# A change to a kernel

A Trainium2 kernel in raw Bass. Each change is traced through the code before it is run; then its result is given, and at the end why.

## The inputs

From the reference program:

~~~python
kernel_name = 'mk_dlrm_tower_d1_rec_r8_702ea5'
~~~

The reference program's inputs, by name, type and shape:

~~~text
r_dense_x: float32 [2048, 128]
ids: int32 [2048, 26]
tbl_0: float32 [1250, 128]
tbl_1: float32 [12500, 128]
tbl_2: float32 [1250, 128]
tbl_3: float32 [125000, 128]
tbl_4: float32 [1250, 128]
tbl_5: float32 [1250, 128]
tbl_6: float32 [1000, 128]
tbl_7: float32 [1000, 128]
tbl_8: float32 [12500, 128]
tbl_9: float32 [1000, 128]
tbl_10: float32 [1000, 128]
tbl_11: float32 [1000, 128]
tbl_12: float32 [1000, 128]
tbl_13: float32 [1250, 128]
tbl_14: float32 [12500, 128]
tbl_15: float32 [1000, 128]
tbl_16: float32 [1000, 128]
tbl_17: float32 [12500, 128]
tbl_18: float32 [12500, 128]
tbl_19: float32 [1000, 128]
tbl_20: float32 [12500, 128]
tbl_21: float32 [1250, 128]
tbl_22: float32 [1000, 128]
tbl_23: float32 [1250, 128]
tbl_24: float32 [1250, 128]
tbl_25: float32 [12500, 128]
W_top1: float32 [479, 512]
b_top1: float32 [512]
W_top2: float32 [512, 256]
b_top2: float32 [256]
W_top3: float32 [256, 1]
~~~

## The kernel

This version passes the check below. Parts that the changes do not touch are left out, as marked.

~~~python
from contextlib import ExitStack
import concourse.bass as bass
from concourse import mybir
# ... lines 4 to 9 stand in the diff
NF = F + 1
H1, H2 = 512, 256
P = 128
TILE = P
# ... lines 14 to 20 stand in the diff
KB = 1
UNIT = 2
UNITS = NOH // UNIT
FILLS = KT // KB
BUFS = 4
GATHERED = tuple(f for f in range(F) if f not in OH_FIELDS)
NG = len(GATHERED)
NV = NG + 1
SLOT_OF = (F,) + GATHERED + OH_FIELDS
QF = 4
QUADS = [range(a, min(NV, a + QF)) for a in range(0, NV, QF)]
NQ = len(QUADS)
assert NOH % UNIT == 0 and KT % KB == 0
S4, SM, HALF_P = 4, 2, 64
GROUPS = TILE // S4
BANKG = 8
GBANKS = GROUPS // BANKG
GCOLS = SM * NF
DQ, DB = 4, 3
LAST_D = DQ * DB + 1
LAST_N = NF // DB
KZ = DQ * NF + LAST_N
ROW_J = NF + LAST_D
# ... lines 44 to 53 stand in the diff
        ps = lambda name, shape: ctx.enter_context(nc.psum_tensor(name, shape, F32))
        sem = lambda name: ctx.enter_context(nc.semaphore(name))
        ident = sb("ident", [P, P])
        row_i = sb("row_i", [P, KT], I32)
        row_of = sb("row_of", [P, KT])
        tab = sb("tab", [P, NOH, 2, KT, D], F32R)
        w1_sb = sb("w1_sb", [P, 2, DB + 1, H1], F32R)
        w2_sb = sb("w2_sb", [P, 2, N1, H2], F32R)
# ... lines 62 to 70 stand in the diff
        zh = sb("zh", [P, 2, S4, DB, GROUPS], F32R)
        zl = sb("zl", [P, 2, S4, DB, GROUPS], F32R)
        xh = sb("xh", [P, STEP], F32R)
        xl = sb("xl", [P, STEP], F32R)
# ... lines 75 to 81 stand in the diff
        ps_g = [ps(f"ps_g{i}", [P, 512]) for i in range(2)]
        ps_o = [ps(f"ps_o{i}", [P, UNIT, STEP]) for i in range(2)]
        ps_l = [ps(f"ps_l{i}", [P, 2, STEP]) for i in range(2)]
        consts_made = sem("consts_made")
        small_in = sem("small_in")
        idx_in = [sem(f"idx_in{i}") for i in range(2)]
        ids_in = [sem(f"ids_in{o}") for o in range(UNITS)]
        x_in = [sem(f"x_in{u}") for u in range(2)]
        rows_in = [[sem(f"rows_in{u}_{k}") for k in range(NQ)] for u in range(2)]
        chunk_in = [sem(f"chunk_in{r}") for r in range(13)]
        chunk_h = sem("chunk_h")
        chunk_l = sem("chunk_l")
        gram_zeroed = sem("gram_zeroed")
        onehot_made = sem("onehot_made")
        onehot_used = sem("onehot_used")
        unit_kept = sem("unit_kept")
        quad_turned = sem("quad_turned")
        quad_kept = sem("quad_kept")
        gram_done = sem("gram_done")
        gram_kept = [sem(f"gram_kept{h}") for h in range(2)]
        turn_out = [sem(f"turn_out{u}") for u in range(2)]
        z_in = [sem(f"z_in{u}") for u in range(2)]
        z_h = sem("z_h")
        z_l = sem("z_l")
# ... lines 106 to 111 stand in the diff
        h2_made = sem("h2_made")
        w3_done = sem("w3_done")
        y_made = sem("y_made")
        y_out = sem("y_out")
# ... lines 116 to 122 stand in the diff
        for n in range(NOH):
            for ks in (range(0, KT // 2), range(KT // 2, KT)):
                chunks.append((n, ks))
        TAB_CHUNKS = len(chunks)
        chunks += [("w1", b) for b in range(DB + 1)] + [("w2", a) for a in range(2)]
        NCHUNKS = len(chunks)
        LOADS = [sum(1 for k in ks if chunk_rows(k) < P) + 1 if n not in ("w1", "w2") else 1 for n, ks in chunks]
        def stage_of(c):
            return stage[:, 512 * (c % NSTAGE):512 * (c % NSTAGE + 1)]
        def chunk_count(c):
            return 16 * sum(LOADS[b] for b in range(c + 1) if b % NSTAGE == c % NSTAGE)
        def chunk_parts(c):
            n, ks = chunks[c]
            at = stage_of(c)
            if n == "w1":
                kz = P if ks == DB else KZ
                src = w1_dense if ks == DB else w1_pairs[:, ks, :]
# ... lines 140 to 149 left out
            for k in ks:
                r = chunk_rows(k)
                if r < P:
                    pieces.append((oh_tables[n][P * k:P * k + r, :], at[0:r, k - a, :],
                                   tab[0:r, n, 0, k, :], tab[0:r, n, 1, k, :]))
            return pieces
        def unit_at(t, o):
            return t * UNITS + o
        def fill_at(t, o, h):
            return (t * UNITS + o) * FILLS + h
        def quad_at(tile, k):
            return tile * NQ + k
        def by_vector(e, a, b, c0, c1):
            return emb[e][:, c0:c1, a:b]
        def x_of(t):
            return emb[t % 2][:].rearrange("p (u g s) f -> p u s g f", u=2, s=S4)[:, :, :, :, 0]
        def by_strip(ap):
# ... lines 167 to 172 stand in the diff
            return ps_g[h % 2][0:P, 0:BANKG * GCOLS].rearrange("p (g c) -> p c g", c=GCOLS)
        @block.gpsimd
        def _(pool):
            nc.gpsimd.memset(ident[:], 0.0).then_inc(consts_made, 1)
            nc.gpsimd.iota(row_i[:], pattern=[[P, KT]], base=0, channel_multiplier=1).then_inc(consts_made, 1)
            pool.wait_ge(consts_made, 2)
            nc.gpsimd.affine_select(out=ident[:], in_=ident[:], compare_op=ALU.not_equal, fill=1.0, base=0,
                                    pattern=[[-1, P]], channel_multiplier=1).then_inc(consts_made, 1)
            def gather(tile):
                u = tile % 2
                if tile < 2:
                    pool.wait_ge(idx_in[tile], 16)
                for k, slots in enumerate(QUADS):
                    if tile >= 2:
                        pool.wait_ge(quad_turned, quad_at(tile - 2, k) + 1)
                    for v in slots:
                        if SLOT_OF[v] == F:
# ... lines 190 to 196 stand in the diff
        @block.sync
        def _(sp):
            def load_x(tile):
                u = tile % 2
                if tile >= 2:
                    sp.wait_ge(quad_turned, quad_at(tile - 2, 0) + 1)
                sp.dma_start(rows[u][:, 0, :], x_t[tile]).then_inc(x_in[u], 16)
            def load_ids(t, o):
# ... lines 205 to 212 stand in the diff
                for src, at, _, _ in chunk_parts(c):
                    sp.dma_start(at, src).then_inc(chunk_in[c % NSTAGE], 16)
            def spread(tile):
                u = tile % 2
                for h in range(2):
# ... lines 218 to 290 stand in the diff
                act.wait_ge(chunk_in[c % NSTAGE], chunk_count(c))
                for _, at, hi, _ in chunk_parts(c):
                    last = nc.scalar.copy(hi, at)
                last.then_inc(chunk_h, 1)
            def keep_unit(t, o):
                n = unit_at(t, o)
                act.wait_ge(onehot_used, fill_at(t, o, FILLS - 1) + 1)
                a = NV + UNIT * o
                nc.scalar.copy(by_vector(t % 2, a, a + UNIT, 0, STEP), ps_o[n % 2][:].rearrange("p f b -> p b f")).then_inc(unit_kept, 1)
            def keep_quad(tile, k):
                m = quad_at(tile, k)
                a, b = QUADS[k][0], QUADS[k][-1] + 1
                cols = TILE * (tile % 2)
                act.wait_ge(quad_turned, m + 1)
                nc.scalar.copy(by_vector(tile // 2 % 2, a, b, cols, cols + TILE), ps_t[m % 2][:, 0:b - a, :].rearrange("p f b -> p b f")
                               ).then_inc(quad_kept, 1)
            def keep_gram(tile):
                if tile:
                    act.wait_ge(turn_out[(tile - 1) % 2], TURN_DMAS * 16 * ((tile + 1) // 2))
                for h in range(1, GBANKS, 2):
                    act.wait_ge(gram_done, GBANKS * tile + h + 1)
                    nc.scalar.copy(gram_of(h), products_of(h)).then_inc(gram_kept[h % 2], 1)
            def split_z(t, u):
                act.wait_ge(z_in[u], Z_DMAS * 16 * (t + 1))
                nc.scalar.copy(zh[0:KZ, u], f32(zl[0:KZ, u])).then_inc(z_h, 1)
# ... lines 316 to 416 stand in the diff
                dve.wait_ge(chunk_h, c + 1)
                for _, at, hi, lo in chunk_parts(c):
                    last = nc.vector.tensor_tensor(lo, at, f32(hi), ALU.subtract)
                last.then_inc(chunk_l, 1)
            def make(t, o, h):
                n = fill_at(t, o, h)
                if h == 0:
                    dve.wait_ge(ids_in[o], 16 * t + 16)
                if n >= BUFS:
                    dve.wait_ge(onehot_used, n - BUFS + 1)
                for i in range(KB):
                    k = KB * h + i
                    r = chunk_rows(k)
                    last = nc.vector.tensor_scalar(onehot[n % BUFS][0:r, i], ids_b[0:r, UNIT * o:UNIT * (o + 1), :],
                                                   row_of[0:r, k:k + 1], None, ALU.is_equal)
                last.then_inc(onehot_made, 1)
            def makes(t, first, end):
                if t < STEPS:
                    for n in range(first, end):
                        make(t, n // FILLS, n % FILLS)
            def keep_gram(tile):
                if tile:
                    dve.wait_ge(turn_out[(tile - 1) % 2], TURN_DMAS * 16 * ((tile + 1) // 2))
                for h in range(0, GBANKS, 2):
                    dve.wait_ge(gram_done, GBANKS * tile + h + 1)
                    nc.vector.tensor_copy(gram_of(h), products_of(h)).then_inc(gram_kept[h % 2], 1)
            def split_z(t, u):
                dve.wait_ge(z_h, 2 * t + u + 1)
                nc.vector.tensor_tensor(zl[0:KZ, u], f32(zl[0:KZ, u]), f32(zh[0:KZ, u]), ALU.subtract
                                        ).then_inc(z_l, 1)
# ... lines 447 to 470 stand in the diff
            for c in range(per):
                chunk(c)
            for o in range(1, UNITS):
                for c in range(per * o, per * (o + 1)):
                    chunk(c)
                    n = FILLS * (o - 1) + BUFS + FILLS // per * (c - per * o)
                    makes(0, n, n + FILLS // per)
            makes(0, FILLS * (UNITS - 1) + BUFS, FILLS * UNITS)
# ... lines 479 to 519 stand in the diff
                n = unit_at(t, o)
                if n >= 2:
                    pe.wait_ge(unit_kept, n - 1)
                if t == 0:
                    pe.wait_ge(chunk_l, 2 * UNIT * (o + 1))
                for h in range(FILLS):
                    m = fill_at(t, o, h)
                    pe.wait_ge(onehot_made, m + 1)
                    for i in range(KB):
                        k = KB * h + i
                        r = chunk_rows(k)
                        for j in range(UNIT):
                            for part in range(2):
                                last = nc.tensor.matmul(
                                    ps_o[n % 2][:, j, :], tab[0:r, UNIT * o + j, part, k, :],
                                    onehot[m % BUFS][0:r, i, j, :], start=(k, j, part) == (0, 0, 0),
                                    stop=(k, j, part) == (KT - 1, UNIT - 1, 1), skip_group_check=True)
                    last.then_inc(onehot_used, 1)
            def quad(tile, k):
                u, m = tile % 2, quad_at(tile, k)
                if m >= 2:
                    pe.wait_ge(quad_kept, m - 1)
                if k == 0:
                    pe.wait_ge(x_in[u], 16 * (tile // 2 + 1))
                n = sum(1 for v in QUADS[k] if SLOT_OF[v] != F)
                pe.wait_ge(rows_in[u][k], 16 * n * (tile // 2 + 1))
                for i, v in enumerate(QUADS[k]):
                    last = nc.tensor.transpose(ps_t[m % 2][:, i, :], rows[u][:, v, :], ident[:])
                last.then_inc(quad_turned, 1)
            def products(tile):
                t, cols = tile // 2, TILE * (tile % 2)
                pe.wait_ge(quad_kept, quad_at(tile, NQ - 1) + 1)
                pe.wait_ge(unit_kept, unit_at(t, UNITS - 1) + 1)
                for h in range(GBANKS):
                    if tile or h >= 2:
                        pe.wait_ge(gram_kept[h % 2], (GBANKS * tile + h) // 2)
                    for g in range(BANKG):
                        b = cols + S4 * (BANKG * h + g)
                        for q in range(S4 // SM):
                            v = emb[t % 2][:, b + SM * q:b + SM * (q + 1), :].rearrange("p b f -> p (b f)")
# ... lines 560 to 604 stand in the diff
            pe.wait_ge(gram_zeroed, 2)
# ... lines 606 to 678 stand in the diff
    a, b = np.triu_indices(NF, k=1)
    row[a, b] = row[b, a] = np.arange(pairs)
    vec = np.array(SLOT_OF)
    laid = np.zeros((KZ, DB, H1), w1.dtype)
    for blk in range(DB):
        for q in range(DQ):
            i = np.arange(NF)
            laid[q * NF + i, blk] = w1[row[vec[i], vec[(i + DB * q + blk + 1) % NF]]]
        i = LAST_N * blk + np.arange(LAST_N)
        laid[DQ * NF:, blk] = w1[row[vec[i], vec[(i + LAST_D) % NF]]]
    arrays["w1_pairs"] = laid
    arrays["w1_dense"] = np.ascontiguousarray(w1[pairs:])
    arrays["w2"] = np.ascontiguousarray(arrays.pop("W_top2").reshape(N1, P, H2).transpose(1, 0, 2))
# ... lines 692 to 702 stand in the diff
~~~

## The check

Each version is built for the chip and then run in the instruction-level simulator with its race detector on. The run must end, and the outputs must be finite and agree with the reference within bounds. A version can fail by a data race, a semaphore race, a deadlock, NaN or inf, wrong values, a read of memory that it has not written, or a refusal by the build. The simulator fills memory that was never written with NaN and refuses most reads of bytes that still belong to an earlier tile.

## Change 1, to the kernel above

~~~diff
--- before.py
+++ after.py
@@ -4,6 +4,7 @@
 F32 = mybir.dt.float32
 F32R = mybir.dt.float32r
 I32 = mybir.dt.int32
+I16 = mybir.dt.int16
 ALU = mybir.AluOpType
 ACT = mybir.ActivationFunctionType
 B, D, F = 2048, 128, 26
@@ -14,7 +15,7 @@
 STEP = 2 * TILE
 TILES, STEPS = B // TILE, B // STEP
 N1, N2 = H1 // P, H2 // P
-OH_FIELDS = (6, 7, 9, 10, 11, 12, 15, 16)
+OH_FIELDS = (6, 7, 9, 10, 11, 12, 15, 16, 19, 22)
 OH_ROWS = 1000
 NOH = len(OH_FIELDS)
 KT = -(-OH_ROWS // P)
@@ -44,10 +45,9 @@
 Z_DMAS = DQ + DB
 TURN_DMAS = 2 * S4
 assert NF * (NF - 1) // 2 == NF * LAST_D and LAST_N * DB == NF and KZ <= P
-PASSES = [(t, 0, STEP) for t in range(STEPS - 1)] + [(STEPS - 1, 0, TILE), (STEPS - 1, TILE, STEP)]
 def chunk_rows(k):
     return min(P, OH_ROWS - P * k)
-def tower_kernel(nc, x, ids, ids_oh, gathered, oh_tables, w1_pairs, w1_dense, w2, w3, b1, b2, out):
+def tower_kernel(nc, x, ids_g, ids_oh, gathered, oh_tables, w1_pairs, w1_dense, w2, w3, b1, b2, out):
     ctx = ExitStack()
     with ctx:
         sb = lambda name, shape, dt=F32: ctx.enter_context(nc.sbuf_tensor(name, shape, dt))
@@ -62,9 +62,9 @@
         w3_sb = sb("w3_sb", [P, N2])
         b1_sb = sb("b1_sb", [P, N1])
         b2_sb = sb("b2_sb", [P, N2])
-        idx = sb("idx", [P, TILES, F], I32)
+        idx = sb("idx", [P, TILES, NG], I32)
         rows = [sb(f"rows{u}", [P, NV, D]) for u in range(2)]
-        ids_b = sb("ids_b", [P, NOH, STEP], I32)
+        ids_b = sb("ids_b", [P, NOH, STEP], I16)
         onehot = [sb(f"onehot{r}", [P, KB, UNIT, STEP], F32R) for r in range(BUFS)]
         emb = [sb(f"emb{e}", [P, STEP, NF]) for e in range(2)]
         gram = sb("gram", [P, SM, NF, GROUPS])
@@ -75,7 +75,8 @@
         h1 = sb("h1", [P, N1 // 2, STEP])
         h1h = sb("h1h", [P, N1, STEP], F32R)
         h1l = sb("h1l", [P, N1, STEP], F32R)
-        h2 = sb("h2", [P, N2, STEP])
+        assert N2 == N1 // 2
+        h2 = h1
         y_sb = sb("y_sb", [1, STEP])
         turn = [nc.dram_tensor(f"turn{u}", (S4 * NF, ROW_J * GROUPS), F32) for u in range(2)]
         ps_t = [ps(f"ps_t{i}", [P, QF, TILE]) for i in range(2)]
@@ -106,6 +107,7 @@
         x_h = sem("x_h")
         x_l = sem("x_l")
         w1_done = sem("w1_done")
+        w1_last = sem("w1_last")
         h1_h = sem("h1_h")
         h1_l = sem("h1_l")
         w2_done = sem("w2_done")
@@ -116,7 +118,6 @@
         block = ctx.enter_context(nc.Block())
         f32 = lambda ap: ap.bitcast(F32)
         x_t = x.rearrange("(t p) d -> t p d", p=TILE)
-        ids_t = ids.rearrange("(t p) f -> p t f", p=TILE)
         stage = emb[1][:].rearrange("p a b -> p (a b)")
         NSTAGE = 13
         chunks = []
@@ -167,6 +168,21 @@
             return ap.rearrange("p (u s g) -> p u s g", s=S4, g=GROUPS)
         def strip_at(s):
             return HALF_P * (s // SM) + NF * (s % SM), s % SM
+        def strip_out(u, s):
+            p, c = strip_at(s)
+            to = turn[u].ap().rearrange("(s i) n -> s i n", s=S4)
+            own = gram[p:p + NF, c].rearrange("p j g -> p (j g)")
+            return [(own, to[s, :, 0:NF * GROUPS]), (own[:, 0:LAST_D * GROUPS], to[s, :, NF * GROUPS:])]
+        def z_back(u):
+            row = ROW_J * GROUPS
+            to = f32(zl[:, u]).rearrange("p s d g -> p s (d g)")
+            return [(bass.AP(turn[u], (DB * q + 1) * GROUPS, [[row + GROUPS, NF], [NF * row, S4], [1, DB * GROUPS]]),
+                     to[NF * q:NF * (q + 1), :, :]) for q in range(DQ)] + [
+                    (bass.AP(turn[u], LAST_D * GROUPS + LAST_N * blk * (row + GROUPS),
+                             [[row + GROUPS, LAST_N], [NF * row, S4], [1, GROUPS]]),
+                     f32(zl[DQ * NF:KZ, u, :, blk, :])) for blk in range(DB)]
+        def last_bank(n):
+            return (ps_o[0], ps_o[1], ps_t[0], ps_t[1])[n][:].rearrange("p a b -> p (a b)")[:, 0:STEP]
         def gram_of(h):
             return gram[0:P].rearrange("p s j g -> p (s j) g")[:, :, BANKG * h:BANKG * (h + 1)]
         def products_of(h):
@@ -190,7 +206,7 @@
                             continue
                         nc.gpsimd.indirect_dma_start(
                             out=rows[u][:, v, :], out_offset=None, in_=gathered[GATHERED.index(SLOT_OF[v])],
-                            in_offset=bass.IndirectOffsetOnAxis(ap=idx[:, tile, SLOT_OF[v]:SLOT_OF[v] + 1], axis=0),
+                            in_offset=bass.IndirectOffsetOnAxis(ap=idx[:, tile, v - 1:v], axis=0),
                         ).then_inc(rows_in[u][k], 16)
             for tile in range(TILES):
                 gather(tile)
@@ -205,8 +221,7 @@
                 if t:
                     sp.wait_ge(onehot_made, fill_at(t - 1, o, FILLS - 1) + 1)
                 fs = slice(UNIT * o, UNIT * (o + 1))
-                sp.dma_start(ids_b[:, fs, :], ids_oh[fs, STEP * t:STEP * (t + 1)].partition_broadcast(P)
-                             ).then_inc(ids_in[o], 16)
+                sp.dma_start(ids_b[:, fs, :], ids_oh[t, fs, :].partition_broadcast(P)).then_inc(ids_in[o], 16)
             def load_chunk(c):
                 if c >= NSTAGE:
                     sp.wait_ge(chunk_l, c - NSTAGE + 1)
@@ -218,73 +233,60 @@
                     sp.wait_ge(gram_kept[h], GBANKS // 2 * (tile + 1))
                 if tile >= 2:
                     sp.wait_ge(z_in[u], Z_DMAS * 16 * (tile // 2))
-                to = turn[u].ap().rearrange("(s i) n -> s i n", s=S4)
-                for s in range(S4):
-                    p, c = strip_at(s)
-                    own = gram[p:p + NF, c].rearrange("p j g -> p (j g)")
-                    sp.dma_start(to[s, :, 0:NF * GROUPS], own).then_inc(turn_out[u], 16)
-                    sp.dma_start(to[s, :, NF * GROUPS:], own[:, 0:LAST_D * GROUPS]).then_inc(turn_out[u], 16)
+                for s in range(S4 // 2 if tile == TILES - 1 else S4):
+                    for src, to in strip_out(u, s):
+                        sp.dma_start(to, src).then_inc(turn_out[u], 16)
             def fetch_z(tile):
                 u = tile % 2
-                row = ROW_J * GROUPS
                 t = tile // 2
                 if t:
                     sp.wait_ge(w1_done, 2 * t)
                 sp.wait_ge(turn_out[u], TURN_DMAS * 16 * (tile // 2 + 1))
-                to = f32(zl[:, u]).rearrange("p s d g -> p s (d g)")
-                for q in range(DQ):
-                    sp.dma_start(to[NF * q:NF * (q + 1), :, :],
-                                 bass.AP(turn[u], (DB * q + 1) * GROUPS, [[row + GROUPS, NF], [NF * row, S4],
-                                                                          [1, DB * GROUPS]])).then_inc(z_in[u], 16)
-                for blk in range(DB):
-                    sp.dma_start(f32(zl[DQ * NF:KZ, u, :, blk, :]),
-                                 bass.AP(turn[u], LAST_D * GROUPS + LAST_N * blk * (row + GROUPS),
-                                         [[row + GROUPS, LAST_N], [NF * row, S4], [1, GROUPS]])
-                                 ).then_inc(z_in[u], 16)
-            def store_y(r):
-                t, a, b = PASSES[r]
-                sp.wait_ge(y_made, r + 1)
-                sp.dma_start(out.rearrange("b o -> o b")[:, STEP * t + a:STEP * t + b], y_sb[:, a:b]
-                             ).then_inc(y_out, 16)
-            sp.dma_start(idx[:, 0, :], ids_t[:, 0, :]).then_inc(idx_in[0], 16)
-            load_ids(0, 0)
-            load_chunk(0)
-            load_chunk(1)
-            sp.dma_start(idx[:, 1:, :], ids_t[:, 1:, :]).then_inc(idx_in[1], 16)
-            for o in range(1, UNITS):
-                load_ids(0, o)
-            for c in range(2, NCHUNKS):
+                for src, to in z_back(u)[:DQ] if tile == TILES - 1 else z_back(u):
+                    sp.dma_start(to, src).then_inc(z_in[u], 16)
+            def store_y(t):
+                sp.wait_ge(y_made, t + 1)
+                sp.dma_start(out.rearrange("b o -> o b")[:, STEP * t:STEP * (t + 1)], y_sb[:]).then_inc(y_out, 16)
+            sp.dma_start(idx[:, 0, :], ids_g[:, 0, :]).then_inc(idx_in[0], 16)
+            for c in range(4):
                 load_chunk(c)
-                if c == 4:
-                    load_x(0)
-                if c == 8:
+            sp.dma_start(idx[:, 1:, :], ids_g[:, 1:, :]).then_inc(idx_in[1], 16)
+            load_x(0)
+            for c in range(4, NCHUNKS):
+                load_chunk(c)
+                if c == 12:
                     load_x(1)
-            for t in range(STEPS):
-                if t:
-                    spread(2 * t - 1)
-                    fetch_z(2 * t - 1)
+            load_x(2)
+            for o in range(UNITS):
+                load_ids(1, o)
+            spread(0)
+            fetch_z(0)
+            load_x(3)
+            for o in range(UNITS):
+                load_ids(2, o)
+            for t in range(1, STEPS):
+                spread(2 * t - 1)
+                fetch_z(2 * t - 1)
                 if t + 1 < STEPS:
                     load_x(2 * t + 2)
-                    if t == 0:
-                        for o in range(UNITS):
-                            load_ids(1, o)
                 if t + 2 < STEPS:
                     load_ids(t + 2, 0)
                     load_ids(t + 2, 1)
+                    load_ids(t + 2, 2)
                 spread(2 * t)
                 fetch_z(2 * t)
                 if t + 1 < STEPS:
                     load_x(2 * t + 3)
-                if t:
+                if t + 2 < STEPS:
+                    load_ids(t + 2, 3)
+                    load_ids(t + 2, 4)
+                if t + 1 < STEPS:
                     store_y(t - 1)
-                if t + 2 < STEPS:
-                    load_ids(t + 2, 2)
-                    load_ids(t + 2, 3)
             spread(TILES - 1)
             fetch_z(TILES - 1)
+            store_y(STEPS - 2)
             store_y(STEPS - 1)
-            store_y(STEPS)
-            sp.wait_ge(y_out, 16 * len(PASSES))
+            sp.wait_ge(y_out, 16 * STEPS)
         @block.scalar
         def _(act):
             def chunk(c):
@@ -316,101 +318,132 @@
             def split_x(t):
                 act.wait_ge(quad_kept, quad_at(2 * t + 1, 0) + 1)
                 nc.scalar.copy(by_strip(xh[:]), x_of(t)).then_inc(x_h, 1)
-            def layer1(r, bank):
-                t, a, b = PASSES[r]
-                act.wait_ge(w1_done, 2 * r + bank + 1)
-                if 2 * r + bank:
-                    act.wait_ge(h1_l, 4 * r + 2 * bank)
+            def layer1(t, bank):
+                act.wait_ge(w1_done, 2 * t + bank + 1)
+                if t and bank == 0:
+                    act.wait_ge(w3_done, t)
+                if 2 * t + bank:
+                    act.wait_ge(h1_l, 4 * t + 2 * bank)
                 for i in range(2):
                     n = 2 * bank + i
-                    nc.scalar.activation(h1[:, i, a:b], ps_l[bank][:, i, a:b], ACT.Relu, bias=b1_sb[:, n:n + 1])
-                    nc.scalar.activation(h1h[:, n, a:b], ps_l[bank][:, i, a:b], ACT.Relu, bias=b1_sb[:, n:n + 1]
+                    nc.scalar.activation(h1[:, i, :], ps_l[bank][:, i, :], ACT.Relu, bias=b1_sb[:, n:n + 1])
+                    nc.scalar.activation(h1h[:, n, :], ps_l[bank][:, i, :], ACT.Relu, bias=b1_sb[:, n:n + 1]
                                          ).then_inc(h1_h, 1)
-            def layer2(r):
-                t, a, b = PASSES[r]
-                act.wait_ge(w2_done, r + 1)
-                if r:
-                    act.wait_ge(w3_done, r)
+            def last_layer1(n):
+                act.wait_ge(w1_last, n + 1)
+                act.wait_ge(w3_done, STEPS - 1)
+                act.wait_ge(h1_l, 4 * (STEPS - 1) + max(0, n - 1))
+                nc.scalar.activation(h1[:, n % 2, :], last_bank(n), ACT.Relu, bias=b1_sb[:, n:n + 1])
+                nc.scalar.activation(h1h[:, n, :], last_bank(n), ACT.Relu, bias=b1_sb[:, n:n + 1]
+                                     ).then_inc(h1_h, 1)
+            def layer2(t):
+                act.wait_ge(w2_done, t + 1)
+                if t:
+                    act.wait_ge(w3_done, t)
                 for n in range(N2):
-                    last = nc.scalar.activation(h2[:, n, a:b], ps_l[0][:, n, a:b], ACT.Relu, bias=b2_sb[:, n:n + 1])
+                    last = nc.scalar.activation(h2[:, n, :], ps_l[0][:, n, :], ACT.Relu, bias=b2_sb[:, n:n + 1])
                 last.then_inc(h2_made, 1)
+            for o in range(UNITS):
+                fs = slice(UNIT * o, UNIT * (o + 1))
+                act.dma_start(ids_b[:, fs, :], ids_oh[0, fs, :].partition_broadcast(P)).then_inc(ids_in[o], 16)
             for dst, src in ((b1_sb, b1), (b2_sb, b2), (w3_sb, w3)):
                 act.dma_start(dst[:], src).then_inc(small_in, 16)
+            act.wait_ge(consts_made, 2)
+            nc.scalar.copy(row_of[:], row_i[:]).then_inc(consts_made, 1)
             act.wait_ge(small_in, 48)
-            per = TAB_CHUNKS // UNITS
-            for c in range(TAB_CHUNKS):
-                chunk(c)
-                if c == per + 1:
-                    keep_quad(0, 0)
+            def chunks_to(a, b):
+                for c in range(a, b):
+                    chunk(c)
+            chunks_to(0, 4)
+            keep_quad(0, 0)
+            chunks_to(4, 6)
             keep_unit(0, 0)
+            chunks_to(6, 8)
+            keep_quad(0, 1)
+            chunks_to(8, 11)
             keep_unit(0, 1)
-            keep_quad(0, 1)
-            for c in range(TAB_CHUNKS, NCHUNKS):
-                chunk(c)
+            keep_quad(0, 2)
+            chunks_to(11, 15)
             keep_unit(0, 2)
-            keep_quad(0, 2)
-            keep_unit(0, 3)
             keep_quad(0, 3)
             keep_quad(0, 4)
+            chunks_to(15, 19)
+            keep_quad(1, 0)
+            keep_unit(0, 3)
+            chunks_to(19, NCHUNKS)
+            keep_unit(0, 4)
+            split_x(0)
             keep_gram(0)
+            keep_quad(1, 1)
             act.wait_ge(chunk_l, NCHUNKS)
-            for t in range(STEPS - 1):
+            keep_unit(1, 0)
+            keep_quad(1, 2)
+            keep_unit(1, 1)
+            keep_quad(1, 3)
+            keep_unit(1, 2)
+            keep_quad(1, 4)
+            keep_unit(1, 3)
+            split_z(0, 0)
+            keep_unit(1, 4)
+            keep_gram(1)
+            for t in range(1, STEPS - 1):
                 a, b = 2 * t, 2 * t + 1
-                if t:
-                    keep_quad(a, 0)
-                    keep_unit(t + 1, 0)
-                    keep_quad(a, 1)
-                    keep_unit(t + 1, 1)
-                    split_z(t - 1, 1)
-                    keep_quad(a, 2)
-                    keep_quad(a, 3)
-                    keep_quad(a, 4)
-                    layer1(t - 1, 0)
-                    keep_gram(a)
+                keep_quad(a, 0)
+                keep_unit(t + 1, 0)
+                keep_quad(a, 1)
+                keep_unit(t + 1, 1)
+                keep_quad(a, 2)
+                split_z(t - 1, 1)
+                keep_unit(t + 1, 2)
+                keep_quad(a, 3)
+                keep_quad(a, 4)
+                layer1(t - 1, 0)
+                keep_gram(a)
                 keep_quad(b, 0)
-                if t:
-                    layer1(t - 1, 1)
-                else:
-                    keep_unit(1, 0)
+                layer1(t - 1, 1)
                 split_x(t)
                 keep_quad(b, 1)
-                if t:
-                    layer2(t - 1)
-                else:
-                    keep_unit(1, 1)
+                keep_unit(t + 1, 3)
                 keep_quad(b, 2)
-                keep_unit(t + 1, 2)
+                layer2(t - 1)
                 keep_quad(b, 3)
+                split_z(t, 0)
+                keep_unit(t + 1, 4)
                 keep_quad(b, 4)
-                keep_unit(t + 1, 3)
-                split_z(t, 0)
                 keep_gram(b)
             t, a, b = STEPS - 1, TILES - 2, TILES - 1
             keep_quad(a, 0)
             keep_quad(a, 1)
             split_z(t - 1, 1)
-            layer1(t - 1, 0)
-            layer1(t - 1, 1)
             keep_quad(a, 2)
             keep_quad(a, 3)
-            layer2(t - 1)
             keep_quad(a, 4)
             keep_gram(a)
             keep_quad(b, 0)
+            keep_quad(b, 1)
+            layer1(t - 1, 0)
+            keep_quad(b, 2)
+            layer1(t - 1, 1)
             split_x(t)
-            keep_quad(b, 1)
-            keep_quad(b, 2)
-            split_z(t, 0)
             keep_quad(b, 3)
             keep_quad(b, 4)
+            split_z(t, 0)
             keep_gram(b)
-            layer1(t, 0)
-            layer1(t, 1)
+            for h in range(2):
+                act.wait_ge(gram_kept[h], GBANKS // 2 * TILES)
+            act.wait_ge(z_in[1], Z_DMAS * 16 * (STEPS - 1))
+            for s in range(S4 // 2, S4):
+                for src, to in strip_out(1, s):
+                    act.dma_start(to, src).then_inc(turn_out[1], 16)
+            layer2(t - 1)
+            act.wait_ge(w1_done, 2 * t)
+            act.wait_ge(turn_out[1], TURN_DMAS * 16 * STEPS)
+            for src, to in z_back(1)[DQ:]:
+                act.dma_start(to, src).then_inc(z_in[1], 16)
+            split_z(t, 1)
+            for n in range(N1):
+                last_layer1(n)
             layer2(t)
-            split_z(t, 1)
-            layer1(t + 1, 0)
-            layer1(t + 1, 1)
-            layer2(t + 1)
         @block.vector
         def _(dve):
             def chunk(c):
@@ -447,24 +480,19 @@
             def split_x(t):
                 dve.wait_ge(x_h, t + 1)
                 nc.vector.tensor_tensor(by_strip(xl[:]), x_of(t), by_strip(f32(xh[:])), ALU.subtract).then_inc(x_l, 1)
-            def layer1(r, bank):
-                t, a, b = PASSES[r]
+            def layer1(t, bank):
                 for i in range(2):
                     n = 2 * bank + i
-                    dve.wait_ge(h1_h, 4 * r + n + 1)
-                    nc.vector.tensor_tensor(h1l[:, n, a:b], h1[:, i, a:b], f32(h1h[:, n, a:b]), ALU.subtract
-                                            ).then_inc(h1_l, 1)
-            def keep_y(r):
-                t, a, b = PASSES[r]
-                dve.wait_ge(w3_done, r + 1)
-                if r:
-                    dve.wait_ge(y_out, 16 * r)
-                nc.vector.tensor_copy(y_sb[:, a:b].rearrange("p (u g s) -> p u s g", g=GROUPS, s=S4),
-                                      by_strip(ps_l[1][0:1, 0, a:b])).then_inc(y_made, 1)
+                    dve.wait_ge(h1_h, 4 * t + n + 1)
+                    nc.vector.tensor_tensor(h1l[:, n, :], h1[:, i, :], f32(h1h[:, n, :]), ALU.subtract).then_inc(h1_l, 1)
+            def keep_y(t):
+                dve.wait_ge(w3_done, t + 1)
+                if t:
+                    dve.wait_ge(y_out, 16 * t)
+                nc.vector.tensor_copy(y_sb[:].rearrange("p (u g s) -> p u s g", g=GROUPS, s=S4),
+                                      by_strip(ps_l[1][0:1, 0, :])).then_inc(y_made, 1)
             for i in range(2):
                 nc.vector.memset(ps_g[i][:], 0.0).then_inc(gram_zeroed, 1)
-            dve.wait_ge(consts_made, 2)
-            nc.vector.tensor_copy(row_of[:], row_i[:]).then_inc(consts_made, 1)
             dve.wait_ge(consts_made, 4)
             per = TAB_CHUNKS // UNITS
             makes(0, 0, BUFS)
@@ -479,41 +507,42 @@
             for c in range(TAB_CHUNKS, NCHUNKS):
                 chunk(c)
             makes(1, 0, BUFS)
+            split_x(0)
             keep_gram(0)
-            for t in range(STEPS - 1):
+            makes(1, BUFS, 4 * FILLS)
+            split_z(0, 0)
+            makes(1, 4 * FILLS, UNITS * FILLS)
+            makes(2, 0, BUFS)
+            keep_gram(1)
+            for t in range(1, STEPS - 1):
                 a, b = 2 * t, 2 * t + 1
-                if t:
-                    makes(t + 1, BUFS, 2 * FILLS)
-                    split_z(t - 1, 1)
-                    makes(t + 1, 2 * FILLS, 2 * FILLS + BUFS)
-                    layer1(t - 1, 0)
-                    keep_gram(a)
-                    layer1(t - 1, 1)
-                else:
-                    makes(1, BUFS, FILLS + 2)
+                makes(t + 1, BUFS, 2 * FILLS + 2)
+                split_z(t - 1, 1)
+                makes(t + 1, 2 * FILLS + 2, 3 * FILLS + BUFS)
+                layer1(t - 1, 0)
+                keep_gram(a)
+                makes(t + 1, 3 * FILLS + BUFS, 3 * FILLS + BUFS + 2)
+                layer1(t - 1, 1)
                 split_x(t)
-                makes(t + 1, 2 * FILLS + BUFS if t else FILLS + 2, UNITS * FILLS)
+                makes(t + 1, 3 * FILLS + BUFS + 2, 4 * FILLS + BUFS)
                 split_z(t, 0)
-                if t:
-                    keep_y(t - 1)
+                makes(t + 1, 4 * FILLS + BUFS, UNITS * FILLS)
                 makes(t + 2, 0, BUFS)
+                keep_y(t - 1)
                 keep_gram(b)
             t, a, b = STEPS - 1, TILES - 2, TILES - 1
             split_z(t - 1, 1)
+            keep_gram(a)
             layer1(t - 1, 0)
             layer1(t - 1, 1)
-            keep_gram(a)
-            keep_y(t - 1)
             split_x(t)
             split_z(t, 0)
             keep_gram(b)
+            keep_y(t - 1)
+            split_z(t, 1)
             layer1(t, 0)
             layer1(t, 1)
-            split_z(t, 1)
             keep_y(t)
-            layer1(t + 1, 0)
-            layer1(t + 1, 1)
-            keep_y(t + 1)
         @block.tensor
         def _(pe):
             def unit(t, o):
@@ -560,45 +589,67 @@
                             last = nc.tensor.matmul(ps_g[h % 2][HALF_P * q:HALF_P * q + GCOLS, GCOLS * g:GCOLS * (g + 1)],
                                                     v, v, start=True, stop=True)
                     last.then_inc(gram_done, 1)
-            def layer1(r, bank):
-                t, a, b = PASSES[r]
-                us = slice(a // TILE, b // TILE)
+            def w1_part(n, wp, blk):
+                return w1_sb[0:P if blk == DB else KZ, wp, blk, P * n:P * (n + 1)]
+            def z_part(vp, blk, a, b):
+                if blk == DB:
+                    return (xh, xl)[vp][:, TILE * a:TILE * b]
+                return (zh, zl)[vp][0:KZ, a:b, :, blk, :].rearrange("p u s g -> p (u s) g")
+            PRODUCTS = ((0, 0), (0, 1), (1, 0))
+            def layer1(t, bank):
                 if bank == 0:
-                    pe.wait_ge(z_l, 2 * t + us.stop)
+                    pe.wait_ge(z_l, 2 * t + 2)
                     pe.wait_ge(x_l, t + 1)
-                    if r:
-                        pe.wait_ge(h2_made, r)
-                elif r:
-                    pe.wait_ge(y_made, r)
+                    if t:
+                        pe.wait_ge(h2_made, t)
+                elif t:
+                    pe.wait_ge(y_made, t)
                 for i in range(2):
-                    cols = slice(P * (2 * bank + i), P * (2 * bank + i + 1))
                     n = 0
-                    for wp, vp in ((0, 0), (0, 1), (1, 0)):
+                    for wp, vp in PRODUCTS:
                         for blk in range(DB + 1):
-                            if blk < DB:
-                                v = (zh, zl)[vp][0:KZ, us, :, blk, :].rearrange("p u s g -> p (u s) g")
-                                w = w1_sb[0:KZ, wp, blk, cols]
-                            else:
-                                v, w = (xh, xl)[vp][:, a:b], w1_sb[:, wp, blk, cols]
-                            last = nc.tensor.matmul(ps_l[bank][:, i, a:b], w, v, start=n == 0, stop=n == 3 * (DB + 1) - 1)
+                            last = nc.tensor.matmul(ps_l[bank][:, i, :], w1_part(2 * bank + i, wp, blk), z_part(vp, blk, 0, 2),
+                                                    start=n == 0, stop=n == 3 * (DB + 1) - 1)
                             n += 1
                 last.then_inc(w1_done, 1)
-            def layer2(r):
-                t, a, b = PASSES[r]
-                pe.wait_ge(h1_l, 4 * r + 4)
+            def last_layer1():
+                t = STEPS - 1
+                pe.wait_ge(x_l, t + 1)
+                for n in range(N1):
+                    for wp, vp in PRODUCTS:
+                        nc.tensor.matmul(last_bank(n), w1_part(n, wp, DB), z_part(vp, DB, 0, 2),
+                                         start=(wp, vp) == (0, 0), stop=False, skip_group_check=True)
+                pe.wait_ge(z_l, 2 * t + 1)
+                for n in range(N1):
+                    for wp, vp in PRODUCTS:
+                        for blk in range(DB):
+                            nc.tensor.matmul(last_bank(n)[:, 0:TILE], w1_part(n, wp, blk), z_part(vp, blk, 0, 1),
+                                             start=False, stop=False, skip_group_check=True)
+                pe.wait_ge(z_l, 2 * t + 2)
+                for n in range(N1):
+                    for wp, vp in PRODUCTS:
+                        for blk in range(DB):
+                            last = nc.tensor.matmul(last_bank(n)[:, TILE:STEP], w1_part(n, wp, blk),
+                                                    z_part(vp, blk, 1, 2), start=False,
+                                                    stop=(wp, blk) == (1, DB - 1), skip_group_check=True)
+                    last.then_inc(w1_last, 1)
+            def layer2(t):
+                if t == STEPS - 1:
+                    pe.wait_ge(h2_made, t)
+                for c in range(N1):
+                    pe.wait_ge(h1_l, 4 * t + c + 1)
+                    for n in range(N2):
+                        for i, (wp, v) in enumerate(((0, h1h), (0, h1l), (1, h1h))):
+                            last = nc.tensor.matmul(ps_l[0][:, n, :], w2_sb[:, wp, c, P * n:P * (n + 1)], v[:, c, :],
+                                                    start=(c, n, i) == (0, 0, 0), stop=(c, n, i) == (N1 - 1, N2 - 1, 2),
+                                                    skip_group_check=True)
+                last.then_inc(w2_done, 1)
+            def layer3(t):
+                pe.wait_ge(h2_made, t + 1)
+                if t == STEPS - 1:
+                    pe.wait_ge(y_made, t)
                 for n in range(N2):
-                    i = 0
-                    for c in range(N1):
-                        for wp, v in ((0, h1h), (0, h1l), (1, h1h)):
-                            last = nc.tensor.matmul(ps_l[0][:, n, a:b], w2_sb[:, wp, c, P * n:P * (n + 1)], v[:, c, a:b],
-                                                    start=i == 0, stop=i == 3 * N1 - 1)
-                            i += 1
-                last.then_inc(w2_done, 1)
-            def layer3(r):
-                t, a, b = PASSES[r]
-                pe.wait_ge(h2_made, r + 1)
-                for n in range(N2):
-                    last = nc.tensor.matmul(ps_l[1][0:1, 0, a:b], w3_sb[:, n:n + 1], h2[:, n, a:b],
+                    last = nc.tensor.matmul(ps_l[1][0:1, 0, :], w3_sb[:, n:n + 1], h2[:, n, :],
                                             start=n == 0, stop=n == N2 - 1)
                 last.then_inc(w3_done, 1)
             pe.wait_ge(consts_made, 4)
@@ -606,73 +657,77 @@
             pe.wait_ge(small_in, 48)
             quad(0, 0)
             unit(0, 0)
+            quad(0, 1)
             unit(0, 1)
-            quad(0, 1)
+            quad(0, 2)
             unit(0, 2)
-            quad(0, 2)
-            unit(0, 3)
             quad(0, 3)
             quad(0, 4)
+            quad(1, 0)
+            unit(0, 3)
+            unit(0, 4)
             products(0)
+            quad(1, 1)
+            unit(1, 0)
+            quad(1, 2)
+            unit(1, 1)
+            quad(1, 3)
+            unit(1, 2)
+            quad(1, 4)
+            unit(1, 3)
+            unit(1, 4)
+            products(1)
             pe.wait_ge(chunk_l, NCHUNKS)
-            for t in range(STEPS - 1):
+            for t in range(1, STEPS - 1):
                 a, b = 2 * t, 2 * t + 1
-                if t:
-                    quad(a, 0)
-                    unit(t + 1, 0)
-                    quad(a, 1)
-                    unit(t + 1, 1)
-                    quad(a, 2)
-                    quad(a, 3)
-                    quad(a, 4)
-                    layer1(t - 1, 0)
-                    products(a)
+                quad(a, 0)
+                unit(t + 1, 0)
+                quad(a, 1)
+                unit(t + 1, 1)
+                quad(a, 2)
+                unit(t + 1, 2)
+                quad(a, 3)
+                quad(a, 4)
+                layer1(t - 1, 0)
+                products(a)
                 quad(b, 0)
-                if t:
-                    layer1(t - 1, 1)
-                else:
-                    unit(1, 0)
+                layer1(t - 1, 1)
                 quad(b, 1)
-                if t:
-                    layer2(t - 1)
-                else:
-                    unit(1, 1)
+                unit(t + 1, 3)
                 quad(b, 2)
-                unit(t + 1, 2)
+                layer2(t - 1)
                 quad(b, 3)
+                unit(t + 1, 4)
                 quad(b, 4)
-                if t:
-                    layer3(t - 1)
-                unit(t + 1, 3)
+                layer3(t - 1)
                 products(b)
             t, a, b = STEPS - 1, TILES - 2, TILES - 1
-            quad(a, 0)
-            quad(a, 1)
+            for k in range(NQ):
+                quad(a, k)
+            products(a)
+            quad(b, 0)
+            quad(b, 1)
             layer1(t - 1, 0)
+            quad(b, 2)
             layer1(t - 1, 1)
-            quad(a, 2)
-            quad(a, 3)
+            quad(b, 3)
+            quad(b, 4)
+            products(b)
             layer2(t - 1)
-            quad(a, 4)
-            products(a)
             layer3(t - 1)
-            for k in range(NQ):
-                quad(b, k)
-            products(b)
-            layer1(t, 0)
-            layer1(t, 1)
+            last_layer1()
             layer2(t)
             layer3(t)
-            layer1(t + 1, 0)
-            layer1(t + 1, 1)
-            layer2(t + 1)
-            layer3(t + 1)
 def kernel(**inputs):
     import numpy as np
     import concourse.bacc as bacc
     from concourse.bass_utils import run_bass_kernel_spmd
     arrays = {name: np.ascontiguousarray(a) for name, a in inputs.items()}
-    arrays["ids_oh"] = np.ascontiguousarray(arrays["ids"][:, list(OH_FIELDS)].T)
+    ids = arrays.pop("ids")
+    assert ids.dtype == np.int32 and max(OH_ROWS, 1) < 1 << 15
+    low = ids.view(np.int16).reshape(B, F, 2)[:, list(OH_FIELDS), 0]
+    arrays["ids_oh"] = np.ascontiguousarray(low.reshape(STEPS, STEP, NOH).transpose(0, 2, 1))
+    arrays["ids_g"] = np.ascontiguousarray(ids[:, list(GATHERED)].reshape(TILES, P, NG).transpose(1, 0, 2))
     w1 = arrays.pop("W_top1")
     pairs = NF * (NF - 1) // 2
     row = np.zeros((NF, NF), np.int64)
@@ -692,11 +747,11 @@
     arrays["w3"] = np.ascontiguousarray(arrays.pop("W_top3").reshape(N2, P).T)
     arrays["b1"] = np.ascontiguousarray(arrays.pop("b_top1").reshape(N1, P).T)
     arrays["b2"] = np.ascontiguousarray(arrays.pop("b_top2").reshape(N2, P).T)
-    nc = bacc.Bacc("TRN2", target_bir_lowering=False, num_devices=1)
+    nc = bacc.Bacc("TRN2", target_bir_lowering=False, num_devices=1, dynamic_dma_scratch_size=8192)
     ap = {name: nc.dram_tensor(name, a.shape, mybir.dt.from_np(a.dtype), kind="ExternalInput").ap()
           for name, a in arrays.items()}
     out = nc.dram_tensor("y", (B, 1), F32, kind="ExternalOutput").ap()
-    tower_kernel(nc, ap["r_dense_x"], ap["ids"], ap["ids_oh"], [ap[f"tbl_{f}"] for f in GATHERED],
+    tower_kernel(nc, ap["r_dense_x"], ap["ids_g"], ap["ids_oh"], [ap[f"tbl_{f}"] for f in GATHERED],
                  [ap[f"tbl_{f}"] for f in OH_FIELDS], ap["w1_pairs"], ap["w1_dense"],
                  ap["w2"], ap["w3"], ap["b1"], ap["b2"], out)
     return run_bass_kernel_spmd(nc, [arrays], core_ids=[0]).results[0]["y"]
~~~

### Trace

1. Hunks in order.
- `I16` is added. `OH_FIELDS` grows to 10: NOH 10, UNITS 5, NG 16, NV 17, QUADS of sizes 4,4,4,4,1, NQ 5, KT = FILLS = 8, TAB_CHUNKS 20, NCHUNKS 26.
- `PASSES` goes; `ids` becomes `ids_g`; `idx` is [P,16,16]; `ids_b` is I16; `h2 = h1`; `w1_last` is new.
- `strip_out`, `z_back`, `last_bank` (ps_o[0], ps_o[1], ps_t[0], ps_t[1]) are helpers. The gather index is `v - 1`.
- SP: new order; the last tile's spread and fetch are split with ACT; `y_out` ends at 16·8.
- ACT: new `w3_done` wait, `last_layer1`, ids loads of step 0, the `row_of` copy, new order.
- DVE: full-width layers, new order, `split_x(0)` before `keep_gram(0)`.
- PE: `last_layer1`, `layer2` with a single start, new waits, new order.
- Host: int16 ids, `ids_g`, scratch 8192.

2. SBUF bytes per partition. ident 512, row_i and row_of 64, tab 10·2·8·128·4 = 81920, w1_sb 16384, w2_sb 8192, w3/b1/b2 32 (up to 96 if padded), idx 1024, rows 2·17·512 = 17408, ids_b 5120, onehot 4·2048 = 8192, emb 2·256·27·4 = 55296, gram 2·27·32·4 = 6912, zh and zl 6144, xh and xl 2048, h1 2048, h1h and h1l 8192, y_sb 1024. The sum is 220512. The Trainium skill, "SBUF — State Buffer", gives 224 KiB active per partition: 229376 − 8192 = 221184. About 600 bytes stay free, so it fits. PSUM stays at 8 banks.

3. Indices. SLOT_OF[v] = GATHERED[v−1] for v in 1..16, and `ids_g` holds the GATHERED columns in order, so `v - 1` is right. The low int16 half holds ids below 1000. `is_equal` reads I16 and converts to fp32, exact at that size.

4. Staging slots. NSTAGE is 13; table chunks are [128,4,128] = 512 columns, w1 chunks 512. emb[1] is first overwritten by `keep_unit(1, 0)`, behind `act.wait_ge(chunk_l, NCHUNKS)`. `keep_quad(1, k)` writes emb[0]. Closed by that wait.

5. Start of ACT against SP. `chunks_to(0, 4)` needs four loads, issued first. `keep_quad(0, 0)` needs quad(0,0), hence `load_x(0)`, which SP issues after chunk 3 with no wait. quad(1,0) needs `load_x(1)`, issued after chunk 12 and before chunk 13's `chunk_l ≥ 1` wait. No cycle here.

6. DVE prologue against PE. per = 4. Chunks 4..7 interleave with fills 4..11; fill n needs onehot_used ≥ n−3. Fill 11 needs 8, the end of unit(0,0), which needs chunk_l ≥ 4 only. unit(0,1) needs chunk_l ≥ 8; chunk 7 precedes fills 10, 11. ACT's chunk 6 follows `keep_unit(0, 0)`, needing fill 7 used; DVE makes fills 6, 7 after chunk 5, which ACT has copied. Next round: chunks 8..11 go with fills 12..19. ACT's chunk 11 follows `keep_unit(0, 1)` (fill 15 used); fills 14, 15 follow chunk 9. Chunks 12..15: chunk 15 follows `keep_unit(0, 2)` (fill 23, after chunk 13) and keep_quad(0,4). Chunk 19 follows keep_quad(1,0) and `keep_unit(0, 3)` (fill 31, after chunk 17). All are met.

7. The moved `split_x(0)` on ACT. It waits `quad_kept ≥ quad_at(1, 0) + 1` = 6; keep_quad(1,0) is the sixth and stands earlier. It reads vector 0 of emb[0] over 256 columns, both halves written. `keep_unit(0, 4)` writes slots 25, 26 only.

8. SP after the chunks: `load_x(2)` waits quad_turned ≥ 1; `load_ids(1, o)` waits onehot_made up to 40; DVE's makes(1,0,4) then gets ids_in[0] = 32. `spread(0)` needs keep_gram(0) on both engines: products(0) needs unit_kept ≥ 5 and quad_kept ≥ 5, both before keep_gram(0) on ACT. `load_ids(2, o)` waits for fill 79; DVE reaches it after split_z(0,0), which needs ACT's split_z(0,0), after `keep_unit(1, 3)` (fill 71, made by makes(1,4,32) before the split). fetch_z(0) is already issued. keep_gram(1) waits turn_out[0] ≥ 128, given by spread(0).

9. Loop, t = 1. PE's unit(2,2) needs fills 16..23 of step 2; DVE makes 18.. after split_z(0,1), which needs ACT's split_z(0,1) after keep_quad(2,2), whose quad precedes unit(2,2). z_in[1] comes from fetch_z(1). quad(2,k) needs load_x(2), done. DVE layer1(0,0) needs fills to 27 (used ≥ 24, unit(2,2)). After keep_gram(2) it makes 28, 29, needing relative onehot_used ≥ 25 and 26, that is unit(2,3) under way. PE's order is products(2), quad(3,0), layer1(0,1), quad(3,1), unit(2,3). quad(3,1) is m = 16 and needs quad_kept ≥ 15, met by keep_quad(2,4). layer1(0,1) has no wait at t = 0; for t−1 ≥ 1 it needs y_made ≥ t−1, from the previous trip. ACT's layer1(0,1) waits h1_l ≥ 2, already given. unit(t+1,4) needs fills 36..39 after DVE split_z(t,0): ACT's split_z follows keep_quad(b,3), whose quad precedes the unit. The ids of t+2 for o = 3, 4 are loaded in trip t, after fill 39 of t+1; SP's next spread needs keep_gram(b), later. The loop turns.

10. xh and zl reuse. `split_x(t)` on ACT follows layer1(t−1,1), which waited w1_done ≥ 2t; DVE's write of xl follows x_h. fetch_z waits w1_done ≥ 2t, which covers zl and, through z_in, zh.

11. `h2 = h1`. ACT layer2(t) waits w2_done, and PE's layer2 waited h1_l ≥ 4t+4, so DVE's reads of h1 are over; that chain also covers ACT's own h1 write, which precedes the incrementing activation on the same queue. layer1(t,0) waits `w3_done ≥ t` before overwriting. `last_layer1` waits w3_done ≥ 7 and h1_l ≥ 28+n−1, so n = 2 waits 29 for the read of slot 0.

12. PE layer2 now starts at h1_l ≥ 4t+1 and writes ps_l[0]. ACT's last read of ps_l[0] increments h1_h to 4t+2, which the first wait does not cover on its face. But PE's wait must come after that read by some chain. PE order: layer1(t−1,1), quad(b,1), unit(t+1,3), quad(b,2), layer2(t−1). quad(b,2) waits quad_kept through keep_quad(b,0), which ACT issues after layer1(t−1,0). The Trainium skill, "PSUM — Partial Sum Buffer", states ScalarE's queue is strict FIFO. In the tail, products(b) waits for keep_quad(b,4). For t = 7, `h2_made ≥ 7` covers ps_l[0]. The single start clears the bank; n = 1 overwrites on clear bits. Closed.

13. `last_bank`. ps_t[0] and ps_t[1] were last read by keep_quad(15,4) and (15,3); products(15) waited quad_kept ≥ 80, and unit_kept ≥ 40 covers ps_o. Each group owns a bank and starts over all 256 columns. ACT reads bank n while PE writes n+1.

14. Tail. SP's spread(14) and fetch_z(14) wait w1_done ≥ 14, reached without SP. ACT's extra DMAs wait gram_kept ≥ 32 and z_in[1] ≥ 7·16·7, matching SP's waits; `turn_out[1] ≥ 128·8` is the full count of 4 + 4 DMAs. DVE keep_y(6) waits y_out ≥ 96; store_y(5) is issued in trip 6. store_y(6) follows fetch_z(15), which needs keep_gram(15), earlier on DVE. layer3(7) waits y_made ≥ 7 before overwriting ps_l[1]. layer3(t−1) writes ps_l[1] after h2_made, which follows ACT's reads.

15. Forecast. No cycle or unordered access was found; SBUF fits narrowly. The riskiest new access is layer2's early write of ps_l[0], closed by `pe.wait_ge(quad_kept, m - 1)` in quad(b,2). A pass is expected.

Verdict before the run: it passes the check (chance of passing: 66 in 100).

### Result

The version passed the check. It also gave the right result on a Trainium2 chip.

## Why change 1 passed

A near version failed with a data race:

~~~text
PsumBankConflict: PSUM bank conflict (core 0): Activation READ(ps_o0) and the earlier PE WRITE(ps_o0) both use PSUM bank 4, partitions 0-31, and nothing orders them: the earlier instruction is PE instruction #3160 and engine Activation is only synchronized with PE instructions through #3151.
Prior Instruction I-6789 :  PE Matmult out=[dt.float32@ps_o0_set+384:[[512, 128], [1, 128]]] in=[dt.float32r@zh_set+448:[[768, 117], [96, 4], [1, 32]], dt.float32r@w1_sb_set+3200:[[4096, 117], [1, 128]]] start_tensor_calc=False stop_tensor_calc=True tile_size=(128, 128) tile_position=(0, 0)  update:S[w1_last]++1
[cut]
~~~

From that version to this one:

~~~diff
--- before.py
+++ after.py
@@ -182,4 +182,6 @@
                              [[row + GROUPS, LAST_N], [NF * row, S4], [1, GROUPS]]),
                      f32(zl[DQ * NF:KZ, u, :, blk, :])) for blk in range(DB)]
+        def last_bank(n):
+            return (ps_o[0], ps_o[1], ps_t[0], ps_t[1])[n][:].rearrange("p a b -> p (a b)")[:, 0:STEP]
         def gram_of(h):
             return gram[0:P].rearrange("p s j g -> p (s j) g")[:, :, BANKG * h:BANKG * (h + 1)]
@@ -332,6 +334,6 @@
                 act.wait_ge(w3_done, STEPS - 1)
                 act.wait_ge(h1_l, 4 * (STEPS - 1) + max(0, n - 1))
-                nc.scalar.activation(h1[:, n % 2, :], ps_o[n // 2][:, n % 2, :], ACT.Relu, bias=b1_sb[:, n:n + 1])
-                nc.scalar.activation(h1h[:, n, :], ps_o[n // 2][:, n % 2, :], ACT.Relu, bias=b1_sb[:, n:n + 1]
+                nc.scalar.activation(h1[:, n % 2, :], last_bank(n), ACT.Relu, bias=b1_sb[:, n:n + 1])
+                nc.scalar.activation(h1h[:, n, :], last_bank(n), ACT.Relu, bias=b1_sb[:, n:n + 1]
                                      ).then_inc(h1_h, 1)
             def layer2(t):
@@ -616,11 +618,11 @@
                 for n in range(N1):
                     for wp, vp in PRODUCTS:
-                        nc.tensor.matmul(ps_o[n // 2][:, n % 2, :], w1_part(n, wp, DB), z_part(vp, DB, 0, 2),
-                                         start=n % 2 == 0 and (wp, vp) == (0, 0), stop=False, skip_group_check=True)
+                        nc.tensor.matmul(last_bank(n), w1_part(n, wp, DB), z_part(vp, DB, 0, 2),
+                                         start=(wp, vp) == (0, 0), stop=False, skip_group_check=True)
                 pe.wait_ge(z_l, 2 * t + 1)
                 for n in range(N1):
                     for wp, vp in PRODUCTS:
                         for blk in range(DB):
-                            nc.tensor.matmul(ps_o[n // 2][:, n % 2, 0:TILE], w1_part(n, wp, blk), z_part(vp, blk, 0, 1),
+                            nc.tensor.matmul(last_bank(n)[:, 0:TILE], w1_part(n, wp, blk), z_part(vp, blk, 0, 1),
                                              start=False, stop=False, skip_group_check=True)
                 pe.wait_ge(z_l, 2 * t + 2)
@@ -628,7 +630,7 @@
                     for wp, vp in PRODUCTS:
                         for blk in range(DB):
-                            last = nc.tensor.matmul(ps_o[n // 2][:, n % 2, TILE:STEP], w1_part(n, wp, blk),
+                            last = nc.tensor.matmul(last_bank(n)[:, TILE:STEP], w1_part(n, wp, blk),
                                                     z_part(vp, blk, 1, 2), start=False,
-                                                    stop=(n % 2, wp, blk) == (1, 1, DB - 1), skip_group_check=True)
+                                                    stop=(wp, blk) == (1, DB - 1), skip_group_check=True)
                     last.then_inc(w1_last, 1)
             def layer2(t):
~~~

The fragile place is the last step's first layer. PE raises `w1_last` once per column block n, and ScalarE reads block n after `act.wait_ge(w1_last, n + 1)` while PE still writes block n+1.

The Trainium skill, "PSUM — Partial Sum Buffer", gives the rule: two engines on one bank and quadrant at once collide, even at different columns. `last_bank` returns `(ps_o[0], ps_o[1], ps_t[0], ps_t[1])[n]`, four tensors of 2 KiB per partition, so each block has its own bank and its own `start`. The wait for n+1 increments covers every write to bank n. Earlier readers of these banks are covered by `products`, which for tile 15 waits quad_kept ≥ 80 and unit_kept ≥ 40.

The near version used `ps_o[n // 2][:, n % 2, :]`, which puts blocks 0 and 1 in one bank. The write in the message is block 1's last matmul. `ps_o0_set+384` is 256 + 128, `w1_sb_set+3200` is 2048 + 1024 + 128 (wp 1, blk 2, n 1), and it updates `w1_last`. ScalarE was synchronized through #3151 and the write is #3160. The nine instructions #3152 to #3160 match block 1's final group, 3 products × 3 values of `blk`, so #3151 is block 0's last matmul, the first increment of `w1_last`. The message is cut before the reading instruction. In the code, `last_layer1(0)` is the ScalarE read of `ps_o[0]` that waits for that first increment only; `last_layer1(1)` waits for #3160 itself. That version on a chip: not run.

The trace in hindsight. Step 13 decided it: "Each group owns a bank". Step 15 ranked `layer2`'s early write as riskiest; the near run points to `last_bank`.

Step 11 writes the wait of `last_layer1` as "h1_l ≥ 28+n−1"; the code has `max(0, n - 1)`, so n = 0 waits for 28, not 27.

Step 13 swaps two banks in "ps_t[0] and ps_t[1] were last read by keep_quad(15,4) and (15,3)": m = 79 reads ps_t[1] and m = 78 reads ps_t[0]. quad_kept ≥ 80 covers both.

Step 14 is false in "spread(14) and fetch_z(14) wait w1_done ≥ 14". Only `fetch_z` has that wait; `spread(14)` waits gram_kept ≥ 30 and z_in[0] ≥ 784.

Step 2's sum of 220512 recounts. It guessed that `dynamic_dma_scratch_size=8192` means bytes per partition; the build's acceptance settles the fit.

To carry over. When a change makes PE signal per block so that another engine reads finished blocks while later ones accumulate, check which PSUM bank each block occupies. The reader's wait must cover every write to that bank and quadrant that is not itself held behind the read by a wait, not only to its own columns.
